# Layer 3: the per-row reciprocal-deviation factors for nodes and edges moved from SBUF tensors to two PSUM banks

A Trainium2 kernel in raw Bass, reviewed for correctness before it was run.

## The reference

~~~python
import numpy as np
import jax
import jax.numpy as jnp
def _softmax(x, axis=-1):
    return jax.nn.softmax(x, axis=axis)
def _gelu(x):
    return jax.nn.gelu(x, approximate=True)
def _silu(x):
    return jax.nn.silu(x)
def _sigmoid(x):
    return jax.nn.sigmoid(x)
def _layernorm(x, axis=-1, eps=1e-05):
    m = jnp.mean(x, axis=axis, keepdims=True)
    v = jnp.var(x, axis=axis, keepdims=True)
    return (x - m) / jnp.sqrt(v + eps)
def _scatter_add(tgt, idx, src, axis=0):
    return tgt.at[idx].add(src)
def _segment_sum(src, seg, n):
    return jax.ops.segment_sum(src, seg, n)
kernel_name = 'mk_gnn_resnorm_d4_gnn_r64_39b743'
def setup_inputs(seed: int=0):
    np.random.seed(seed)
    _w = jnp.asarray
    def _rec_inputs():
        import jax
        import jax.numpy as jnp
        _gk = jax.random.key(seed)
        x = -0.000202 + 1 * jax.random.normal(jax.random.fold_in(_gk, 1), (50000, 128), jnp.float32)
        src = jax.random.randint(jax.random.fold_in(_gk, 2), (25000,), 0, 50000, jnp.int32)
        dst = jnp.minimum((50000 * jax.random.uniform(jax.random.fold_in(_gk, 3), (25000,)) ** 2.0).astype(jnp.int32), 49999)
        _o = jnp.argsort(dst, stable=True)
        src = src[_o]
        dst = dst[_o]
        edge_weight = 0.000937891 + 0.999965 * jax.random.normal(jax.random.fold_in(_gk, 13), (25000,), jnp.float32)
        edge_weight1 = 0.000614103 + 0.999867 * jax.random.normal(jax.random.fold_in(_gk, 14), (25000, 1), jnp.float32)
        return (x, src, dst, edge_weight, edge_weight1)
    x, src, dst, edge_weight, edge_weight1 = _rec_inputs()
    def _L0_gnn_setup():
        import jax, jax.numpy as jnp
        import numpy as np
        N_NODES = 50000
        NEG_SLOPE = 0.01
        def leaky_relu(x):
            return jnp.where(x >= 0, x, NEG_SLOPE * x)
        key = jax.random.key(seed)
        ks = jax.random.split(key, 6)
        n_edges = 12500
        in_dim, out_dim = (128, 128)
        nf = jax.random.normal(ks[0], (N_NODES, in_dim), dtype=jnp.float32)
        traj = jax.random.normal(ks[1], (n_edges,), dtype=jnp.float32)
        src = jax.random.randint(ks[2], (n_edges,), 0, N_NODES)
        dst = jax.random.randint(ks[3], (n_edges,), 0, N_NODES)
        W_edge = jax.random.normal(ks[4], (2 * in_dim + 1, out_dim), dtype=jnp.float32) / np.sqrt(2 * in_dim + 1)
        b_edge = jnp.zeros((out_dim,), dtype=jnp.float32)
        W_node = jax.random.normal(ks[5], (out_dim + in_dim, out_dim), dtype=jnp.float32) / np.sqrt(out_dim + in_dim)
        b_node = jnp.zeros((out_dim,), dtype=jnp.float32)
        return {'nf': nf, 'traj': traj, 'src': src, 'dst': dst, 'W_edge': W_edge, 'b_edge': b_edge, 'W_node': W_node, 'b_node': b_node}
    _L0_gnn_all = _L0_gnn_setup()
    _L0_gnn_in = {k: v for k, v in _L0_gnn_all.items() if k in ('W_edge', 'b_edge', 'W_node', 'b_node')}
    del _L0_gnn_all
    def _L1_gnn_setup():
        import jax, jax.numpy as jnp
        import numpy as np
        import math
        HEADS = 8
        CH = 16
        SCALE = 1.0 / math.sqrt(CH)
        def _transformer_conv(x, src, dst, qw, qb, kw, kb, vw, vb, sw, sb):
            N = x.shape[0]
            q = (x @ qw + qb).reshape(N, HEADS, CH)
            k = (x @ kw + kb).reshape(N, HEADS, CH)
            v = (x @ vw + vb).reshape(N, HEADS, CH)
            alpha = jnp.sum(q[dst] * k[src], axis=-1) * SCALE
            m = jax.ops.segment_max(alpha, dst, num_segments=N)
            a = jnp.exp(alpha - m[dst])
            denom = jax.ops.segment_sum(a, dst, num_segments=N)
            a = a / denom[dst]
            msg = v[src] * a[:, :, None]
            out = jax.ops.segment_sum(msg, dst, num_segments=N).reshape(N, HEADS * CH)
            return out + x @ sw + sb
        key = jax.random.key(seed)
        ks = jax.random.split(key, 16)
        N, E, IN = (50000, 12500, 128)
        D = HEADS * CH
        def lin(k, fi, fo):
            return jax.random.normal(k, (fi, fo), jnp.float32) / math.sqrt(fi)
        inp = {'x': jax.random.normal(ks[0], (N, IN), jnp.float32), 'edge_index': jax.random.randint(ks[1], (2, E), 0, N, dtype=jnp.int64), 'edge_attr': jax.random.normal(ks[2], (E, 1), jnp.float32), 'q_w0': lin(ks[3], IN, D), 'q_b0': jnp.zeros((D,), jnp.float32), 'k_w0': lin(ks[4], IN, D), 'k_b0': jnp.zeros((D,), jnp.float32), 'v_w0': lin(ks[5], IN, D), 'v_b0': jnp.zeros((D,), jnp.float32), 's_w0': lin(ks[6], IN, D), 's_b0': jnp.zeros((D,), jnp.float32), 'q_w1': lin(ks[7], D, D), 'q_b1': jnp.zeros((D,), jnp.float32), 'k_w1': lin(ks[8], D, D), 'k_b1': jnp.zeros((D,), jnp.float32), 'v_w1': lin(ks[9], D, D), 'v_b1': jnp.zeros((D,), jnp.float32), 's_w1': lin(ks[10], D, D), 's_b1': jnp.zeros((D,), jnp.float32)}
        return inp
    _L1_gnn_all = _L1_gnn_setup()
    _L1_gnn_in = {k: v for k, v in _L1_gnn_all.items() if k in ('q_w0', 'q_b0', 'k_w0', 'k_b0', 'v_w0', 'v_b0', 's_w0', 's_b0', 'q_w1', 'q_b1', 'k_w1', 'k_b1', 'v_w1', 'v_b1', 's_w1', 's_b1')}
    del _L1_gnn_all
    def _L2_gnn_setup():
        import jax, jax.numpy as jnp
        import numpy as np
        N = 100000
        E = 12500
        D = 128
        H = 4
        C = D // H
        EDGE_DIM = 1
        NEG_SLOPE = 0.2
        LN_EPS = 1e-05
        key = jax.random.key(seed)
        ks = jax.random.split(key, 12)
        s = 0.05
        return {'x': jax.random.normal(ks[0], (N, D), jnp.float32), 'edge_index': jax.random.randint(ks[1], (2, E), 0, N, jnp.int32), 'edge_attr': jax.random.uniform(ks[2], (E, EDGE_DIM), jnp.float32), 'W_l': jax.random.normal(ks[3], (D, H * C), jnp.float32) * s, 'b_l': jnp.zeros((H * C,), jnp.float32), 'W_r': jax.random.normal(ks[4], (D, H * C), jnp.float32) * s, 'b_r': jnp.zeros((H * C,), jnp.float32), 'W_e': jax.random.normal(ks[5], (EDGE_DIM, H * C), jnp.float32) * s, 'att': jax.random.normal(ks[6], (H, C), jnp.float32) * s, 'bias': jnp.zeros((H * C,), jnp.float32), 'ln_w': jnp.ones((D,), jnp.float32), 'ln_b': jnp.zeros((D,), jnp.float32)}
    _L2_gnn_all = _L2_gnn_setup()
    _L2_gnn_in = {k: v for k, v in _L2_gnn_all.items() if k in ('W_l', 'b_l', 'W_r', 'b_r', 'W_e', 'att', 'bias', 'ln_w', 'ln_b')}
    del _L2_gnn_all
    def _L3_gnn_setup():
        import jax, jax.numpy as jnp
        import numpy as np
        N_NODES = 50000
        N_EDGES = 12500
        D = 128
        key = jax.random.key(seed)
        k1, k2, k3, k4 = jax.random.split(key, 4)
        x = jax.random.normal(k1, (N_NODES, D), dtype=jnp.float32)
        src = jax.random.randint(k2, (N_EDGES,), 0, N_NODES, dtype=jnp.int64)
        dst = jax.random.randint(k3, (N_EDGES,), 0, N_NODES, dtype=jnp.int64)
        W = jax.random.normal(k4, (D, D), dtype=jnp.float32) * (1.0 / np.sqrt(D))
        return {'x': x, 'src': src, 'dst': dst, 'W': W}
    _L3_gnn_all = _L3_gnn_setup()
    _L3_gnn_in = {k: v for k, v in _L3_gnn_all.items() if k in ('W',)}
    del _L3_gnn_all
    return {'x': x, 'src': src, 'dst': dst, 'edge_weight': edge_weight, 'edge_weight1': edge_weight1, 'L0_gnn_W_edge': _L0_gnn_in['W_edge'], 'L0_gnn_b_edge': _L0_gnn_in['b_edge'], 'L0_gnn_W_node': _L0_gnn_in['W_node'], 'L0_gnn_b_node': _L0_gnn_in['b_node'], 'L1_gnn_q_w0': _L1_gnn_in['q_w0'], 'L1_gnn_q_b0': _L1_gnn_in['q_b0'], 'L1_gnn_k_w0': _L1_gnn_in['k_w0'], 'L1_gnn_k_b0': _L1_gnn_in['k_b0'], 'L1_gnn_v_w0': _L1_gnn_in['v_w0'], 'L1_gnn_v_b0': _L1_gnn_in['v_b0'], 'L1_gnn_s_w0': _L1_gnn_in['s_w0'], 'L1_gnn_s_b0': _L1_gnn_in['s_b0'], 'L1_gnn_q_w1': _L1_gnn_in['q_w1'], 'L1_gnn_q_b1': _L1_gnn_in['q_b1'], 'L1_gnn_k_w1': _L1_gnn_in['k_w1'], 'L1_gnn_k_b1': _L1_gnn_in['k_b1'], 'L1_gnn_v_w1': _L1_gnn_in['v_w1'], 'L1_gnn_v_b1': _L1_gnn_in['v_b1'], 'L1_gnn_s_w1': _L1_gnn_in['s_w1'], 'L1_gnn_s_b1': _L1_gnn_in['s_b1'], 'L2_gnn_W_l': _L2_gnn_in['W_l'], 'L2_gnn_b_l': _L2_gnn_in['b_l'], 'L2_gnn_W_r': _L2_gnn_in['W_r'], 'L2_gnn_b_r': _L2_gnn_in['b_r'], 'L2_gnn_W_e': _L2_gnn_in['W_e'], 'L2_gnn_att': _L2_gnn_in['att'], 'L2_gnn_bias': _L2_gnn_in['bias'], 'L2_gnn_ln_w': _L2_gnn_in['ln_w'], 'L2_gnn_ln_b': _L2_gnn_in['ln_b'], 'L3_gnn_W': _L3_gnn_in['W']}
def reference(x, src, dst, edge_weight, edge_weight1, L0_gnn_W_edge, L0_gnn_b_edge, L0_gnn_W_node, L0_gnn_b_node, L1_gnn_q_w0, L1_gnn_q_b0, L1_gnn_k_w0, L1_gnn_k_b0, L1_gnn_v_w0, L1_gnn_v_b0, L1_gnn_s_w0, L1_gnn_s_b0, L1_gnn_q_w1, L1_gnn_q_b1, L1_gnn_k_w1, L1_gnn_k_b1, L1_gnn_v_w1, L1_gnn_v_b1, L1_gnn_s_w1, L1_gnn_s_b1, L2_gnn_W_l, L2_gnn_b_l, L2_gnn_W_r, L2_gnn_b_r, L2_gnn_W_e, L2_gnn_att, L2_gnn_bias, L2_gnn_ln_w, L2_gnn_ln_b, L3_gnn_W):
    import jax
    import jax.numpy as jnp
    def _L0_gnn_ref(nf, traj, src, dst, W_edge, b_edge, W_node, b_node):
        import jax, jax.numpy as jnp
        import numpy as np
        N_NODES = 50000
        NEG_SLOPE = 0.01
        def leaky_relu(x):
            return jnp.where(x >= 0, x, NEG_SLOPE * x)
        ef = jnp.concatenate([nf[src], nf[dst], traj[:, None]], axis=-1)
        msg = leaky_relu(ef @ W_edge + b_edge)
        red_msg = jax.ops.segment_sum(msg, dst, num_segments=N_NODES)
        in_feat = jnp.concatenate([nf, red_msg], axis=-1)
        out_nf = leaky_relu(in_feat @ W_node + b_node)
        return out_nf
    def _L1_gnn_ref(x, edge_index, edge_attr, q_w0, q_b0, k_w0, k_b0, v_w0, v_b0, s_w0, s_b0, q_w1, q_b1, k_w1, k_b1, v_w1, v_b1, s_w1, s_b1):
        import jax, jax.numpy as jnp
        import numpy as np
        import math
        HEADS = 8
        CH = 16
        SCALE = 1.0 / math.sqrt(CH)
        def _transformer_conv(x, src, dst, qw, qb, kw, kb, vw, vb, sw, sb):
            N = x.shape[0]
            q = (x @ qw + qb).reshape(N, HEADS, CH)
            k = (x @ kw + kb).reshape(N, HEADS, CH)
            v = (x @ vw + vb).reshape(N, HEADS, CH)
            alpha = jnp.sum(q[dst] * k[src], axis=-1) * SCALE
            m = jax.ops.segment_max(alpha, dst, num_segments=N)
            a = jnp.exp(alpha - m[dst])
            denom = jax.ops.segment_sum(a, dst, num_segments=N)
            a = a / denom[dst]
            msg = v[src] * a[:, :, None]
            out = jax.ops.segment_sum(msg, dst, num_segments=N).reshape(N, HEADS * CH)
            return out + x @ sw + sb
        src, dst = (edge_index[0], edge_index[1])
        h = _transformer_conv(x, src, dst, q_w0, q_b0, k_w0, k_b0, v_w0, v_b0, s_w0, s_b0)
        h = jax.nn.relu(h)
        h = _transformer_conv(h, src, dst, q_w1, q_b1, k_w1, k_b1, v_w1, v_b1, s_w1, s_b1)
        return h
    def _L2_gnn_ref(x, edge_index, edge_attr, W_l, b_l, W_r, b_r, W_e, att, bias, ln_w, ln_b):
        import jax, jax.numpy as jnp
        import numpy as np
        N = 100000
        E = 12500
        D = 128
        H = 4
        C = D // H
        EDGE_DIM = 1
        NEG_SLOPE = 0.2
        LN_EPS = 1e-05
        n = x.shape[0]
        loops = jnp.arange(n, dtype=edge_index.dtype)
        src = jnp.concatenate([edge_index[0], loops])
        tgt = jnp.concatenate([edge_index[1], loops])
        ea = jnp.concatenate([edge_attr, jnp.broadcast_to(edge_attr.mean(0), (n, edge_attr.shape[1]))], axis=0)
        x_l = (x @ W_l + b_l).reshape(n, H, C)
        x_r = (x @ W_r + b_r).reshape(n, H, C)
        e_emb = (ea @ W_e).reshape(-1, H, C)
        x_j = x_l[src]
        m = jax.nn.leaky_relu(x_j + x_r[tgt] + e_emb, NEG_SLOPE)
        logits = jnp.einsum('ehc,hc->eh', m, att)
        lmax = jax.ops.segment_max(logits, tgt, num_segments=n)
        lmax = jnp.where(jnp.isfinite(lmax), lmax, 0.0)
        ex = jnp.exp(logits - lmax[tgt])
        den = jax.ops.segment_sum(ex, tgt, num_segments=n)
        alpha = ex / (den[tgt] + 1e-16)
        out = jax.ops.segment_sum(alpha[..., None] * x_j, tgt, num_segments=n)
        out = out.reshape(n, H * C) + bias
        out = jax.nn.gelu(out, approximate=False)
        h = out + x
        mu = jnp.mean(h, axis=-1, keepdims=True)
        var = jnp.mean((h - mu) ** 2, axis=-1, keepdims=True)
        return (h - mu) * jax.lax.rsqrt(var + LN_EPS) * ln_w + ln_b
    def _L3_gnn_ref(x, src, dst, W):
        import jax, jax.numpy as jnp
        import numpy as np
        N_NODES = 50000
        N_EDGES = 12500
        D = 128
        h_in = x
        agg = jax.ops.segment_sum(x[src], dst, num_segments=N_NODES)
        h = agg @ W.T
        h = jax.nn.relu(h)
        h = h + h_in
        return h
    edge_index = jnp.stack([src, dst])
    x = _layernorm(x + _L0_gnn_ref(x, edge_weight, src, dst, L0_gnn_W_edge, L0_gnn_b_edge, L0_gnn_W_node, L0_gnn_b_node), axis=-1)
    x = _layernorm(x + _L1_gnn_ref(x, edge_index, edge_weight1, L1_gnn_q_w0, L1_gnn_q_b0, L1_gnn_k_w0, L1_gnn_k_b0, L1_gnn_v_w0, L1_gnn_v_b0, L1_gnn_s_w0, L1_gnn_s_b0, L1_gnn_q_w1, L1_gnn_q_b1, L1_gnn_k_w1, L1_gnn_k_b1, L1_gnn_v_w1, L1_gnn_v_b1, L1_gnn_s_w1, L1_gnn_s_b1), axis=-1)
    x = _layernorm(x + _L2_gnn_ref(x, edge_index, edge_weight1, L2_gnn_W_l, L2_gnn_b_l, L2_gnn_W_r, L2_gnn_b_r, L2_gnn_W_e, L2_gnn_att, L2_gnn_bias, L2_gnn_ln_w, L2_gnn_ln_b), axis=-1)
    x = _layernorm(x + _L3_gnn_ref(x, src, dst, L3_gnn_W), axis=-1)
    return x
_drawn_inputs = setup_inputs
def setup_inputs(seed=0):
    import zlib
    import numpy as np
    out = dict(_drawn_inputs(seed))
    spreads = {'L0_gnn_b_edge': (0.0, 0.362),
     'L0_gnn_b_node': (0.0, 0.1),
     'L1_gnn_q_b0': (0.0, 0.8),
     'L1_gnn_k_b0': (0.0, 0.8),
     'L1_gnn_v_b0': (0.0, 0.275),
     'L1_gnn_s_b0': (0.0, 0.1),
     'L1_gnn_q_b1': (0.0, 0.8),
     'L1_gnn_k_b1': (0.0, 0.8),
     'L1_gnn_v_b1': (0.0, 0.1),
     'L1_gnn_s_b1': (0.0, 0.1),
     'L2_gnn_b_l': (0.0, 0.1),
     'L2_gnn_b_r': (0.0, 0.8),
     'L2_gnn_bias': (0.0, 0.1),
     'L2_gnn_ln_w': (1.0, 0.2),
     'L2_gnn_ln_b': (0.0, 0.1)}
    factors = {'edge_weight': 5.431,
     'edge_weight1': 8.0,
     'L2_gnn_W_r': 8.0,
     'L2_gnn_W_e': 8.0,
     'L2_gnn_att': 8.0}
    for name, (base, spread) in spreads.items():
        noise = np.random.default_rng([zlib.crc32(name.encode()), seed]).standard_normal(out[name].shape)
        drawn = base * np.exp(spread * noise) if base else spread * noise
        out[name] = jnp.asarray(drawn.astype(out[name].dtype))
    for name, factor in factors.items():
        out[name] = (out[name] * factor).astype(out[name].dtype)
    return out
~~~

## The kernel before

This version passed the check below.

Parts that the change does not touch are left out, as marked.

~~~python
from contextlib import ExitStack
import concourse.bass as bass
from concourse import mybir
from concourse.alu_op_type import AluOpType as ALU
F32 = mybir.dt.float32
BF16 = mybir.dt.bfloat16
I32 = mybir.dt.int32
U8 = mybir.dt.uint8
ACT = mybir.ActivationFunctionType
AX_X = mybir.AxisListType.X
P = 128
NODES, EDGES = 50000, 25000
TILE = 512
STEPS = 49
EDGE_ROWS = STEPS * TILE
NODE_ROWS = 2 * STEPS * TILE
TABLE_ROWS = NODE_ROWS + EDGE_ROWS
COLS = EDGE_ROWS // P
HALF = COLS // 2
FAR = float(2 ** 100)
EPS = 1e-5
DEN_EPS = 1e-16
LN_EXP = "natural_log_exp_and_others"
ROUND = 6
ROW_SLOTS, EARLY_TILES = 3, 12
# ... lines 26 to 35 left out
class Step:
# ... lines 37 to 41 left out
    def group(self, lag):
# ... lines 43 to 45 left out
        return g, (0 if self.tile(lag) else 2), (3 if self.tile(lag + 1) else 2)
# ... lines 47 to 72 left out
def setup(nc, io, h):
    with ExitStack() as ctx:
        ctx.enter_context(nc.cleanup_on_exit())
        sem = lambda name: nc.alloc_semaphore("i_" + name)
        sb = lambda name, shape, dt=F32: ctx.enter_context(nc.sbuf_tensor("i_" + name, shape, dt))
        bank = lambda name: ctx.enter_context(nc.psum_tensor("i_" + name, [P, TILE], F32))
# ... lines 79 to 101 left out
        turned_rows = sb("turned_rows", [P, COLS])
        psw, psm, psr, psc, psy = (bank(n) for n in ("psw", "psm", "psr", "psc", "psy"))
        psb = [bank(f"psb{k}") for k in range(2)]
        src_landed = [sem(f"src_landed{s}") for s in range(src_slots)]
        (indexed, loaded, numbered, chain, rows_zero, src1_ready, up_ready, masks_ready, masks_stored, conts_landed,
# ... lines 107 to 391 left out
def layer0(nc, io, h):
    with ExitStack() as ctx:
        ctx.enter_context(nc.cleanup_on_exit())
        sem = lambda name: nc.alloc_semaphore("e_" + name)
        sb = lambda name, shape, dt=F32: ctx.enter_context(nc.sbuf_tensor(name, shape, dt))
        ps = lambda name, banks: ctx.enter_context(nc.psum_tensor(name, [P, banks, TILE], F32))
# ... lines 398 to 420 left out
        def _(pool):
            def step(t):
                n = t.tile(0).n
# ... lines 424 to 434 left out
        def _(sp):
# ... lines 436 to 439 left out
            def step(t):
                now, (g, a, b) = t.tile(0), t.group(4)
# ... lines 442 to 457 left out
        def _(pe):
# ... lines 459 to 473 left out
            def step(t):
                soon, now, last, old = t.tile(-1), t.tile(0), t.tile(1), t.tile(2)
# ... lines 476 to 519 left out
        def _(act):
# ... lines 521 to 525 left out
            def step(t):
                soon, now, last, old = t.tile(-1), t.tile(0), t.tile(1), t.tile(2)
# ... lines 528 to 569 left out
        def _(dve):
            nc.vector.memset(erow[:, :, :], 0.0).then_inc(erow_zero, 1)
            def step(t):
                now, last, old = t.tile(0), t.tile(1), t.tile(2)
# ... lines 574 to 642 left out
def conv(nc, io, h, layer):
    with ExitStack() as ctx:
        ctx.enter_context(nc.cleanup_on_exit())
        tag = f"c{layer}_"
        sem = lambda name: nc.alloc_semaphore(tag + name)
        sb = lambda name, shape, dt=F32: ctx.enter_context(nc.sbuf_tensor(tag + name, shape, dt))
        bank = lambda name: ctx.enter_context(nc.psum_tensor(tag + name, [P, TILE], F32))
# ... lines 650 to 672 left out
        var, lnv, rstd = sb("var", [P, 2, 12]), sb("lnv", [P, 12]), sb("rstd", [P, 2, 12])
        psT = [bank(f"psT{k}") for k in range(2)]
        psQ, psV, psA = bank("psQ"), bank("psV"), bank("psA")
        psE = [bank(f"psE{k}") for k in range(3)]
        far_landed, src_landed, dst_landed, node_landed, x1n_landed, x1e_landed, node_stored, edge_stored = [
            [sem(f"{n}{s}") for s in range(2)] for n in
# ... lines 679 to 692 left out
        def _(pool):
# ... lines 694 to 697 left out
            def step(t):
                now = t.tile(0)
# ... lines 700 to 705 left out
        def _(sp):
# ... lines 707 to 712 left out
            def step(t):
                now, last, (g, a, b) = t.tile(0), t.tile(1), t.group(2)
                soon = t.tile(-1)
# ... lines 716 to 746 left out
                old = t.tile(3)
# ... lines 748 to 753 left out
        def _(pe):
# ... lines 755 to 793 left out
            def step_spread(t):
                now, old, soon = t.tile(0), t.tile(2), t.tile(-1)
# ... lines 796 to 821 left out
            def step(t):
                now, last = t.tile(0), t.tile(1)
# ... lines 824 to 842 left out
        def _(act):
# ... lines 844 to 860 left out
            def step(t):
                now, last, old, (g, a, b) = t.tile(0), t.tile(1), t.tile(2), t.group(1)
# ... lines 863 to 922 left out
        def _(dve):
# ... lines 924 to 937 left out
            def add_x1(t, g, k):
                now, old = t.tile(0), t.tile(2)
# ... lines 940 to 947 left out
            def step(t):
                now, last, (g, a, b) = t.tile(0), t.tile(1), t.group(1)
# ... lines 950 to 973 left out
                soon = t.tile(-1)
# ... lines 975 to 1023 left out
def layer2(nc, io, h):
    with ExitStack() as ctx:
        ctx.enter_context(nc.cleanup_on_exit())
        sem = lambda name: nc.alloc_semaphore("g_" + name)
        sb = lambda name, shape, dt=F32: ctx.enter_context(nc.sbuf_tensor("g_" + name, shape, dt))
        ps = lambda name, banks: ctx.enter_context(nc.psum_tensor("g_" + name, [P, banks, TILE], F32))
# ... lines 1030 to 1034 left out
        logits = nc.dram_tensor("logits", (runs, 2, heads, runs * TILE), F32, kind="Internal").ap()
        shares = nc.dram_tensor("shares", (runs, 3, heads, runs * TILE), F32, kind="Internal").ap()
# ... lines 1037 to 1091 left out
        def _(pool):
            def step(t):
                now = t.tile(0)
# ... lines 1095 to 1373 left out
                link(nc.vector.scalar_tensor_tensor(out=own[:, :], in0=far_at(s), scalar=FAR, in1=packed[:, 1, :],
                                                    op0=ALU.add, op1=ALU.subtract, reverse1=True))
                link(nc.vector.tensor_tensor(top[:, :], packed[:, 0, :], own[:, :], ALU.max))
                wait(dve, m_rows, s)
                nc.vector.tensor_tensor_scan(m_here[:, :], far_at(s), top[:, :], -FAR, ALU.add,
                                             ALU.max).then_inc(top_done, 1)
            def maximum_between_chunks(s):
                dve.wait_ge(m_rows, s + 1)
                link(nc.vector.tensor_copy(m_row[:, :, 1:chunks + 1],
                                           psA[0:1, 0, 0:P].rearrange("o (h c) -> o h c", h=heads)))
                flat = lambda x: x.rearrange("o h c -> o (h c)")
                link(nc.vector.tensor_tensor_scan(flat(m_in[:, :, :]), flat(reach_row[:, s, :, :]), flat(m_row[:, :, :]),
                                                  -FAR, ALU.add, ALU.max))
                nc.vector.tensor_copy(m_line[:, :].rearrange("o (h c) -> o h c", h=heads),
                                      m_in[:, :, 0:chunks]).then_inc(m_lined, 1)
                link(nc.vector.tensor_copy(m_row[:, :, 0:1], m_in[:, :, chunks:chunks + 1]))
            def exponents(s):
                dve.wait_ge(m_cols, s + 1)
                wait(dve, shares_stored, 16 * s)
                link(nc.vector.tensor_copy(m[:, 0:1], psA[:, 0, P:P + 1]))
                link(nc.vector.scalar_tensor_tensor(out=m[:, 1:chunk + 1], in0=reach[:, s, :], scalar=m[:, 0:1],
                                                    in1=m_here[:, :], op0=ALU.add, op1=ALU.max))
                link(nc.vector.tensor_tensor(drop[:, :], m[:, 0:chunk], m[:, 1:chunk + 1], ALU.subtract))
                nc.vector.tensor_tensor(expo[:, 1, :], packed[:, 0, :], m[:, 1:chunk + 1], ALU.subtract)
                link(nc.vector.tensor_tensor(expo[:, 2, :], own[:, :], m[:, 1:chunk + 1], ALU.subtract))
                nc.vector.scalar_tensor_tensor(out=expo[:, 0, :], in0=drop[:, :], scalar=0.0, in1=far_at(s),
                                               op0=ALU.min, op1=ALU.add).then_inc(args_ready, 1)
            def running_sum(s):
                dve.wait_ge(exps_ready, s + 1)
                wait(dve, d_rows, s)
                link(nc.vector.tensor_tensor(both[:, :], expo[:, 1, :], expo[:, 2, :], ALU.add))
                link(nc.vector.tensor_tensor_scan(c_here[:, :], expo[:, 0, :], zeros[:, :], 1.0, ALU.mult, ALU.add))
                nc.vector.tensor_tensor_scan(d_here[:, :], expo[:, 0, :], both[:, :], 0.0, ALU.mult,
                                             ALU.add).then_inc(sums_done, 1)
            def sum_between_chunks(s):
                dve.wait_ge(d_rows, s + 1)
                link(nc.vector.tensor_copy(d_row[:, :, :, 1:chunks + 1],
                                           psA[0:1, 0, 0:2 * P].rearrange("o (k h c) -> o k h c", k=2, h=heads)))
                flat = lambda x: x.rearrange("o h c -> o (h c)")
                link(nc.vector.tensor_tensor_scan(flat(d_in[:, :, :]), flat(d_row[:, 0, :, :]), flat(d_row[:, 1, :, :]),
                                                  0.0, ALU.mult, ALU.add))
                nc.vector.tensor_copy(d_line[:, :].rearrange("o (h c) -> o h c", h=heads),
                                      d_in[:, :, 0:chunks]).then_inc(d_lined, 1)
                link(nc.vector.tensor_copy(d_row[:, 1, :, 0:1], d_in[:, :, chunks:chunks + 1]))
            def weights(s):
                dve.wait_ge(d_cols, s + 1)
                link(nc.vector.tensor_copy(den[:, 0:1], psA[:, 0, 2 * P:2 * P + 1]))
                link(nc.vector.scalar_tensor_tensor(out=den[:, 1:chunk + 1], in0=c_here[:, :], scalar=den[:, 0:1],
                                                    in1=d_here[:, :], op0=ALU.mult, op1=ALU.add))
                link(nc.vector.tensor_scalar(den[:, :], den[:, :], DEN_EPS, None, ALU.add))
                link(nc.vector.reciprocal(rden[:, :], den[:, 1:chunk + 1]))
                link(nc.vector.tensor_tensor(expo[:, 0, :], expo[:, 0, :], den[:, 0:chunk], ALU.mult))
                nc.vector.tensor_tensor(expo[:, :, :], expo[:, :, :],
                                        rden[:, :].rearrange("p (o j) -> p o j", o=1).to_broadcast([P, 3, chunk]),
                                        ALU.mult).then_inc(shares_ready, 1)
            nc.vector.memset(att_a[:, :], 0.0)
            nc.vector.memset(att_s[:, :], 0.0)
            nc.vector.memset(zeros[:, :], 0.0)
            nc.vector.memset(ones[:, :], 1.0)
            nc.vector.memset(m_row[:, :, :], -FAR)
            nc.vector.memset(d_row[:, :, :, :], 0.0)
            link(nc.vector.memset(reach_row[:, :, :, :], -FAR))
            every_head = h.att_m[:, :].rearrange("p (h f) -> p h f", h=heads)[:, :, 0]
            nc.vector.tensor_copy(att_a[:, 0:heads], every_head)
            nc.vector.tensor_copy(att_s[:, 32:32 + heads], every_head).then_inc(att_ready, 1)
            dve.wait_ge(far_landed, 16 * heads)
            for s in range(runs):
                nc.vector.tensor_tensor_scan(reach[:, s, :], far_at(s), zeros[:, :], 0.0, ALU.add,
                                             ALU.min).then_inc(reach_ready, 1)
            dve.wait_ge(reach_turned, 1)
            for s in range(runs):
                nc.vector.tensor_copy(reach_row[:, s, :, 1:chunks + 1],
                                      psT[0:1, s // 4, P * (s % 4):P * (s % 4 + 1)].rearrange(
                                          "o (h c) -> o h c", h=heads)).then_inc(reach_kept, 1)
            dve.wait_ge(reach_kept, runs)
            for c in range(ends):
                now = is_tile(c)
                d, e0, e1, e2 = c - behind, c - lag, c - 1 - lag, c - 2 - lag
                g1, g2 = d - 1, d - 2
                s1, s2 = run_at(c, runs + 1), run_at(c, runs + 2)
                (a, b), (a2, b2) = blocks_of(g1), blocks_of(g2)
                if s1 is not None:
                    running_maximum(s1)
                if is_tile(e0):
                    v = values[:, e0 % ring, :, :]
                    dve.wait_ge(share_landed[e0 % 2], 64 * (e0 // 2 + 1))
                    nc.vector.tensor_tensor(v, v, share[:, e0 % 2, 1:3, :], ALU.mult).then_inc(weighed, 1)
                if is_tile(e2):
                    dve.wait_ge(rstd1_ready, g2 + 1)
                    wait(dve, n1e_turned, e2)
                    scaled(n1[:, 2:3, :], pre1[:, 2:3, :], rstd1[:, 8:12], 1, n1e_ready)
                if s2 is not None:
                    running_sum(s2)
                if is_tile(e0):
                    v = values[:, e0 % ring, :, :]
                    dve.wait_ge(weighed, e0 + 1)
                    nc.vector.tensor_tensor(v[:, 0, :], v[:, 0, :], v[:, 1, :], ALU.add).then_inc(summed, 1)
                if is_tile(g1):
                    wait(dve, n1n_ready, g1)
                    wait(dve, sq1_ready, g1)
                    dve.wait_ge(en_ready, g1 + 1)
                    dve.wait_ge(node_landed[g1 % 4], 16 * (g1 // 4 + 1))
                    nc.vector.tensor_tensor(pre1[:, 0:2, :], psP[:, :, :], xn[:, g1 % 4, :, :],
                                            ALU.add).then_inc(pre1n_ready, 1)
                if is_tile(e1):
                    wait(dve, n1e_ready, e1)
                    wait(dve, sq1_ready, g1)
                    dve.wait_ge(ee_ready, e1 + 1)
                    dve.wait_ge(x2e_landed[e1 % 4], 16 * (e1 // 4 + 1))
                    nc.vector.tensor_tensor(pre1[:, 2, :], psU[:, 0, :], x2e[:, e1 % 4, :],
                                            ALU.add).then_inc(pre1e_ready, 1)
                if is_tile(e0):
                    v = values[:, e0 % ring, :, :]
                    dve.wait_ge(summed, e0 + 1)
                    wait(dve, ge_ready, e0 - 1)
                    nc.vector.tensor_tensor_scan(agg[:, e0 % 2, :], share[:, e0 % 2, 0, :], v[:, 0, :],
                                                 0.0 if e0 == 0 else agg[:, 1 - e0 % 2, TILE - 1:TILE],
                                                 ALU.mult, ALU.add).then_inc(agg_ready, 1)
                if now:
                    dve.wait_ge(v_kept, c + 1)
                    dve.wait_ge(ew_landed[c % 2], 16 * (c // 2 + 1))
                    wait(dve, z_added, c)
                    nc.vector.scalar_tensor_tensor(out=zw[:, :], in0=ew[:, c % 2, :], scalar=h.col("w_e"),
                                                   in1=values[:, c % ring, 0, :], op0=ALU.mult,
                                                   op1=ALU.add).then_inc(zw_ready, 1)
                if s1 is not None:
                    maximum_between_chunks(s1)
                if now:
                    dve.wait_ge(z_ready, c + 1)
                    dve.wait_ge(v_kept, c + 1)
                    wait(dve, zsl_ready, c)
                    nc.vector.scalar_tensor_tensor(out=low[:, :], in0=psZ[:, 0, :], scalar=h.b_self[:, :],
                                                   in1=values[:, c % ring, 1, :], op0=ALU.add,
                                                   op1=ALU.add).then_inc(low_ready, 1)
                    dve.wait_ge(z_ready, c + 1)
                    dve.wait_ge(zw_ready, c + 1)
                    wait(dve, zl_ready, c)
                    nc.vector.scalar_tensor_tensor(out=z[:, :], in0=psZ[:, 0, :], scalar=h.col("b_r"), in1=zw[:, :],
                                                   op0=ALU.add, op1=ALU.add).then_inc(z_added, 1)
                if s2 is not None:
                    sum_between_chunks(s2)
                if s1 is not None:
                    exponents(s1)
                if is_tile(g2):
                    wait(dve, node_stored[g2 % 2], 16 * (g2 // 2))
                    dve.wait_ge(fn_ready, g2 + 1)
                    nc.vector.tensor_tensor(pre2[:, g2 % 2, 0:2, :], psP[:, :, :], xn[:, g2 % 4, :, :],
                                            ALU.add).then_inc(pre2n_ready, 1)
                if is_group(g1):
                    dve.wait_ge(sq1_ready, g1 + 1)
                    wait(dve, lnv1_ready, g1)
                    sums(var1[:, 4 * a:4 * b], sq1[:, a:b, :], var1_ready)
                if now:
                    dve.wait_ge(low_ready, c + 1)
                    wait(dve, a_ready, c)
                    nc.vector.scalar_tensor_tensor(out=zsl[:, :], in0=low[:, :], scalar=0.2, in1=low[:, :],
                                                   op0=ALU.mult, op1=ALU.max).then_inc(zsl_ready, 1)
                    dve.wait_ge(z_added, c + 1)
                    wait(dve, a_ready, c)
                    nc.vector.scalar_tensor_tensor(out=zl[:, :], in0=z[:, :], scalar=0.2, in1=z[:, :],
                                                   op0=ALU.mult, op1=ALU.max).then_inc(zl_ready, 1)
                if s2 is not None:
                    weights(s2)
                if is_tile(e2):
                    wait(dve, edge_stored[e2 % 2], 16 * (e2 // 2))
                    dve.wait_ge(fe_ready, e2 + 1)
                    nc.vector.tensor_tensor(pre2[:, g2 % 2, 2, :], psU[:, 0, :], x2e[:, e2 % 4, :],
                                            ALU.add).then_inc(pre2e_ready, 1)
def layer3(nc, io, h):
    with ExitStack() as ctx:
        ctx.enter_context(nc.cleanup_on_exit())
        sem = lambda name: nc.alloc_semaphore("f_" + name)
        sb = lambda name, shape, dt=F32: ctx.enter_context(nc.sbuf_tensor("f_" + name, shape, dt))
        bank = lambda name: ctx.enter_context(nc.psum_tensor("f_" + name, [P, TILE], F32))
        table = io["x3"]
        in_slots, cont_slots, pair_slots = 8, 4, 4
        pairs = (STEPS + 1) // 2
        rows = sb("rows", [P, STEPS, TILE])
        x3r, cont = sb("x3r", [P, in_slots, TILE]), sb("cont", [P, cont_slots, TILE], U8)
        xn, sqn = sb("xn", [P, pair_slots, 2, 2, TILE]), sb("sqn", [P, 2, 2, TILE])
        varn, lnvn, rstdn = (sb(n, [P, 16]) for n in ("varn", "lnvn", "rstdn"))
        sqe, vare, lnve, rstde = sb("sqe", [P, 2, TILE]), sb("vare", [P, 8]), sb("lnve", [P, 8]), sb("rstde", [P, 8])
        red, reluT = sb("red", [P, 2, TILE]), sb("reluT", [P, 2, TILE])
        sq, var, lnv, rstd = sb("sq", [P, TILE]), sb("var", [P, 4]), sb("lnv", [P, 4]), sb("rstd", [P, 4])
        psT, psY, psE = ([bank(f"{n}{k}") for k in range(2)] for n in ("psT", "psY", "psE"))
        x3_landed = [sem(f"x3_landed{s}") for s in range(in_slots)]
        src_landed = [sem(f"src_landed{s}") for s in range(in_slots)]
        cont_landed = [sem(f"cont_landed{s}") for s in range(cont_slots)]
        pair_landed, pair_stored = [[sem(f"{n}{s}") for s in range(pair_slots)] for n in ("pair_landed", "pair_stored")]
        (scattered, sqn_ready, varn_ready, lnvn_ready, rstdn_ready, x4_ready, sqe_ready, vare_ready, lnve_ready,
         rstde_ready, xs_ready, xr_ready, turned, red_ready, y_ready, relu_ready, e_ready, pre_ready, sq_ready,
         var_ready, lnv_ready, rstd_ready, out_ready) = map(sem, (
             "scattered", "sqn_ready", "varn_ready", "lnvn_ready", "rstdn_ready", "x4_ready", "sqe_ready", "vare_ready",
             "lnve_ready", "rstde_ready", "xs_ready", "xr_ready", "turned", "red_ready", "y_ready", "relu_ready",
             "e_ready", "pre_ready", "sq_ready", "var_ready", "lnv_ready", "rstd_ready", "out_ready"))
        block = ctx.enter_context(nc.Block())
        ends = STEPS + 7
        is_pair = lambda k: 0 <= k < pairs
        per_row = lambda columns, n: columns.rearrange("p (b o) -> p b o", o=1).to_broadcast([P, n, P])
        def tiles_of(k):
            return 2 if 2 * k + 1 < STEPS else 1
        def flat(ap):
            return ap.rearrange("p t b n -> p (t b n)")
        def stores_of(s):
            return 16 * sum(tiles_of(k) for k in range(s, pairs, pair_slots))
        def loads_to(k):
            return 16 * sum(tiles_of(i) for i in range(k % pair_slots, k + 1, pair_slots))
        @block.gpsimd
        def _(pool):
            for n in range(STEPS):
                wait(pool, src_landed[n % in_slots], 64 * (n // in_slots))
                for j in range(4):
                    pool.indirect_dma_start(out=quarters(rows[:, n, :])[j], out_offset=None, in_=table,
                                            in_offset=edge_index(h.src_row, n, j)).then_inc(src_landed[n % in_slots], 16)
            for s in range(pair_slots):
                pool.wait_ge(pair_stored[s], stores_of(s))
            for n in range(STEPS):
                pool.wait_ge(out_ready, n + 1)
                for j in range(4):
                    pool.indirect_dma_start(out=io["out"], out_offset=edge_index(h.end_i, n, j),
                                            in_=quarters(rows[:, n, :])[j], in_offset=None,
                                            bounds_check=NODE_ROWS - 1, oob_is_err=False).then_inc(scattered, 16)
            pool.wait_ge(scattered, 64 * STEPS)
        @block.sync
        def _(sp):
            def load_pair(k):
                s = k % pair_slots
                wait(sp, pair_stored[s], 16 * 2 * (k // pair_slots))
                for t in range(tiles_of(k)):
                    sp.dma_start(xn[:, s, t, :, :], node_rows(table, 2 * k + t)).then_inc(pair_landed[s], 16)
            def load_edges(n):
                s = n % in_slots
                wait(sp, sq_ready, n - in_slots + 1)
                wait(sp, out_ready, n - in_slots + 1)
                sp.dma_start(by_row(x3r[:, s, :]), edge_rows(table, n)).then_inc(x3_landed[s], 16)
                wait(sp, red_ready, n - cont_slots + 1)
                sp.dma_start(cont[:, n % cont_slots, :], h.cont_flat[:, n * TILE:(n + 1) * TILE].to_broadcast([P, TILE])
                             ).then_inc(cont_landed[n % cont_slots], 16)
            load_pair(0)
            load_edges(0)
            for c in range(STEPS + 1):
                if is_pair(c + 1):
                    load_pair(c + 1)
                if c + 1 < STEPS:
                    load_edges(c + 1)
                if is_pair(c - 1):
                    s = (c - 1) % pair_slots
                    sp.wait_ge(x4_ready, c)
                    for t in range(tiles_of(c - 1)):
                        sp.dma_start(node_rows(io["out"], 2 * (c - 1) + t), xn[:, s, t, :, :]).then_inc(pair_stored[s], 16)
            for s in range(pair_slots):
                sp.wait_ge(pair_stored[s], stores_of(s))
        @block.tensor
        def _(pe):
            for c in range(ends):
                e1, e2, e3 = c - 1, c - 2, c - 3
                if is_tile(e1):
                    pe.wait_ge(xs_ready, e1 + 1)
                    wait(pe, red_ready, e1 - 1)
                    for o, x in zip(quarters(psT[e1 % 2]), quarters(rows[:, e1, :])):
                        ins = nc.tensor.transpose(o, x, h.w["ident"][:, :])
                    ins.then_inc(turned, 1)
                if is_tile(e2):
                    pe.wait_ge(red_ready, e2 + 1)
                    wait(pe, relu_ready, e2 - 1)
                    nc.tensor.matmul(psY[e2 % 2][:, :], h.w["w3t"][:, :], red[:, e2 % 2, :],
                                     start=True, stop=True).then_inc(y_ready, 1)
                if is_tile(e3):
                    pe.wait_ge(relu_ready, e3 + 1)
                    wait(pe, pre_ready, e3 - 1)
                    for o, x in zip(quarters(psE[e3 % 2]), quarters(reluT[:, e3 % 2, :])):
                        ins = nc.tensor.matmul(o, x, h.w["center"][:, :], start=True, stop=True)
                    ins.then_inc(e_ready, 1)
        @block.scalar
        def _(act):
            nc.scalar.preload_act_table_set(LN_EXP)
            for c in range(ends):
                e0, e1, e3, e5, e6 = c, c - 1, c - 3, c - 5, c - 6
                if is_tile(e0):
                    s = e0 % in_slots
                    act.wait_ge(src_landed[s], 64 * (e0 // in_slots + 1))
                    act.wait_ge(x3_landed[s], 16 * (e0 // in_slots + 1))
                    wait(act, vare_ready, e0)
                    nc.scalar.activation(sqe[:, 0, :], rows[:, e0, :], ACT.Square)
                    nc.scalar.activation(sqe[:, 1, :], x3r[:, s, :], ACT.Square).then_inc(sqe_ready, 1)
                if is_pair(c):
                    s, n = c % pair_slots, tiles_of(c)
                    act.wait_ge(pair_landed[s], loads_to(c))
                    wait(act, varn_ready, c)
                    nc.scalar.activation(flat(sqn[:, 0:n, :, :]), flat(xn[:, s, 0:n, :, :]),
                                         ACT.Square).then_inc(sqn_ready, 1)
                if is_tile(e1):
                    act.wait_ge(vare_ready, e1 + 1)
                    nc.scalar.activation(lnve[:, :], vare[:, :], ACT.Ln, bias=h.eps[:, :],
                                         scale=1.0 / P).then_inc(lnve_ready, 1)
                    act.wait_ge(lnve_ready, e1 + 1)
                    wait(act, xr_ready, e1)
                    nc.scalar.activation(rstde[:, :], lnve[:, :], ACT.Exp, scale=-0.5).then_inc(rstde_ready, 1)
                if is_pair(c - 1):
                    n = 8 * tiles_of(c - 1)
                    act.wait_ge(varn_ready, c)
                    nc.scalar.activation(lnvn[:, 0:n], varn[:, 0:n], ACT.Ln, bias=h.eps4[:, :],
                                         scale=(1.0 + EPS / 4) / P).then_inc(lnvn_ready, 1)
                    act.wait_ge(lnvn_ready, c)
                    wait(act, x4_ready, c - 1)
                    nc.scalar.activation(rstdn[:, 0:n], lnvn[:, 0:n], ACT.Exp, scale=-0.5).then_inc(rstdn_ready, 1)
                if is_tile(e3):
                    act.wait_ge(y_ready, e3 + 1)
                    wait(act, e_ready, e3 - 1)
                    nc.scalar.activation(reluT[:, e3 % 2, :], psY[e3 % 2][:, :], ACT.Relu).then_inc(relu_ready, 1)
                if is_tile(e5):
                    act.wait_ge(pre_ready, e5 + 1)
                    wait(act, var_ready, e5)
                    nc.scalar.activation(sq[:, :], x3r[:, e5 % in_slots, :], ACT.Square).then_inc(sq_ready, 1)
                if is_tile(e6):
                    act.wait_ge(var_ready, e6 + 1)
                    nc.scalar.activation(lnv[:, :], var[:, :], ACT.Ln, bias=h.eps[:, :],
                                         scale=1.0 / P).then_inc(lnv_ready, 1)
                    act.wait_ge(lnv_ready, e6 + 1)
                    wait(act, out_ready, e6)
                    nc.scalar.activation(rstd[:, :], lnv[:, :], ACT.Exp, scale=-0.5).then_inc(rstd_ready, 1)
        @block.vector
        def _(dve):
            for c in range(ends):
                e1, e2, e4, e6 = c - 1, c - 2, c - 4, c - 6
                if is_tile(e1):
                    dve.wait_ge(sqe_ready, e1 + 1)
                    wait(dve, lnve_ready, e1)
                    nc.vector.tensor_reduce(vare[:, :], by_row(sqe[:, :, :].rearrange("p t n -> p (t n)")),
                                            AX_X, ALU.add).then_inc(vare_ready, 1)
                if is_pair(c - 1):
                    n = tiles_of(c - 1)
                    dve.wait_ge(sqn_ready, c)
                    wait(dve, lnvn_ready, c - 1)
                    nc.vector.tensor_reduce(varn[:, 0:8 * n], by_row(flat(sqn[:, 0:n, :, :])), AX_X,
                                            ALU.add).then_inc(varn_ready, 1)
                if is_tile(e6):
                    dve.wait_ge(sq_ready, e6 + 1)
                    wait(dve, lnv_ready, e6)
                    nc.vector.tensor_reduce(var[:, :], by_row(sq[:, :]), AX_X, ALU.add).then_inc(var_ready, 1)
                if is_tile(e2):
                    dve.wait_ge(turned, e2 + 1)
                    dve.wait_ge(cont_landed[e2 % cont_slots], 16 * (e2 // cont_slots + 1))
                    wait(dve, y_ready, e2 - 1)
                    wait(dve, red_ready, e2)
                    nc.vector.tensor_tensor_scan(red[:, e2 % 2, :], cont[:, e2 % cont_slots, :], psT[e2 % 2][:, :],
                                                 0.0 if e2 == 0 else red[:, 1 - e2 % 2, TILE - 1:TILE],
                                                 ALU.mult, ALU.add).then_inc(red_ready, 1)
                if is_tile(e1):
                    s = e1 % in_slots
                    dve.wait_ge(rstde_ready, e1 + 1)
                    nc.vector.tensor_tensor(by_row(rows[:, e1, :]), by_row(rows[:, e1, :]), per_row(rstde[:, 0:4], 4),
                                            ALU.mult).then_inc(xs_ready, 1)
                    nc.vector.scalar_tensor_tensor(out=by_row(x3r[:, s, :]), in0=by_row(x3r[:, s, :]), scalar=2.0,
                                                   in1=per_row(rstde[:, 4:8], 4), op0=ALU.mult,
                                                   op1=ALU.mult).then_inc(xr_ready, 1)
                if is_pair(c - 1):
                    s, n = (c - 1) % pair_slots, tiles_of(c - 1)
                    dve.wait_ge(rstdn_ready, c)
                    nc.vector.tensor_tensor(by_row(flat(xn[:, s, 0:n, :, :])), by_row(flat(xn[:, s, 0:n, :, :])),
                                            per_row(rstdn[:, 0:8 * n], 8 * n), ALU.mult).then_inc(x4_ready, 1)
                if is_tile(e4):
                    s = e4 % in_slots
                    dve.wait_ge(e_ready, e4 + 1)
                    dve.wait_ge(xr_ready, e4 + 1)
                    nc.vector.tensor_tensor(x3r[:, s, :], psE[e4 % 2][:, :], x3r[:, s, :], ALU.add).then_inc(pre_ready, 1)
# ... lines 1740 to 1744 left out
def build(nc, io):
    with ExitStack() as ctx:
        sb = lambda name, shape, dt=F32: ctx.enter_context(nc.sbuf_tensor(name, shape, dt))
# ... lines 1748 to 1765 left out
        io["x1b"] = nc.dram_tensor("table_x1b", (NODE_ROWS, P), F32, kind="Internal").ap()
        h.src1_flat = nc.dram_tensor("src1_flat", (1, EDGE_ROWS), F32, kind="Internal").ap()
        h.last_flat = nc.dram_tensor("last_flat", (1, COLS), I32, kind="Internal").ap()
        h.cont_flat = nc.dram_tensor("cont_flat", (1, EDGE_ROWS), U8, kind="Internal").ap()
        with nc.sbuf_tensor("cont", [P, EDGE_ROWS], U8) as h.cont:
            with ExitStack() as early:
                early.enter_context(nc.cleanup_on_exit())
                h.xd0 = early.enter_context(nc.sbuf_tensor("xd0", [P, EARLY_TILES, TILE], F32))
                h.xs0 = early.enter_context(nc.sbuf_tensor("xs0", [P, ROW_SLOTS, TILE], F32))
                h.xd0_landed = [nc.alloc_semaphore(f"xd0_landed{s}") for s in range(EARLY_TILES)]
                h.xs0_landed = [nc.alloc_semaphore(f"xs0_landed{s}") for s in range(ROW_SLOTS)]
                setup(nc, io, h)
                layer0(nc, io, h)
        with nc.sbuf_tensor("far", [P, EDGE_ROWS], BF16) as h.far:
# ... lines 1780 to 1829 left out
def program(nc, shapes, kinds=None):
    io = {n: nc.dram_tensor(f"in_{n}", s, t, kind="ExternalInput").ap() for n, (s, t) in shapes.items()}
    for name in ("x1", "h1", "x2", "x3"):
        io[name] = nc.dram_tensor(f"table_{name}", (TABLE_ROWS, P), F32, kind=kinds or "Internal").ap()
    io["far"] = nc.dram_tensor("far_row", (1, EDGE_ROWS), BF16, kind="Internal").ap()
    io["row_of"] = nc.dram_tensor("row_of", (NODE_ROWS, 1), I32, kind=kinds or "Internal").ap()
    io["out"] = nc.dram_tensor("out", (NODE_ROWS, P), F32, kind="ExternalOutput").ap()
# ... lines 1837 to 1846 left out
~~~

## The change

The last layer normalises node rows and edge rows with factors that the Scalar engine computes as `Exp(-0.5 * Ln(...))` and the Vector engine multiplies in. This version keeps those factors, `rstdn` and `rstde`, in two PSUM banks that layer 3 did not use, so that the Scalar engine writes to the memory it sits closer to. `node_factors` and `edge_factors` each take a full bank, and `rstdn` and `rstde` become views of their first 16 and 8 columns. The instruction stream, the semaphores and the arithmetic stay as they were.

~~~diff
--- before.py
+++ after.py
@@ -1550,13 +1550,15 @@
         pairs = (STEPS + 1) // 2
         rows = sb("rows", [P, STEPS, TILE])
         x3r, cont = sb("x3r", [P, in_slots, TILE]), sb("cont", [P, cont_slots, TILE], U8)
         xn, sqn = sb("xn", [P, pair_slots, 2, 2, TILE]), sb("sqn", [P, 2, 2, TILE])
-        varn, lnvn, rstdn = (sb(n, [P, 16]) for n in ("varn", "lnvn", "rstdn"))
-        sqe, vare, lnve, rstde = sb("sqe", [P, 2, TILE]), sb("vare", [P, 8]), sb("lnve", [P, 8]), sb("rstde", [P, 8])
+        varn, lnvn = (sb(n, [P, 16]) for n in ("varn", "lnvn"))
+        sqe, vare, lnve = sb("sqe", [P, 2, TILE]), sb("vare", [P, 8]), sb("lnve", [P, 8])
         red, reluT = sb("red", [P, 2, TILE]), sb("reluT", [P, 2, TILE])
         sq, var, lnv, rstd = sb("sq", [P, TILE]), sb("var", [P, 4]), sb("lnv", [P, 4]), sb("rstd", [P, 4])
         psT, psY, psE = ([bank(f"{n}{k}") for k in range(2)] for n in ("psT", "psY", "psE"))
+        node_factors, edge_factors = bank("node_factors"), bank("edge_factors")
+        rstdn, rstde = node_factors[:, 0:16], edge_factors[:, 0:8]
         x3_landed = [sem(f"x3_landed{s}") for s in range(in_slots)]
         src_landed = [sem(f"src_landed{s}") for s in range(in_slots)]
         cont_landed = [sem(f"cont_landed{s}") for s in range(cont_slots)]
         pair_landed, pair_stored = [[sem(f"{n}{s}") for s in range(pair_slots)] for n in ("pair_landed", "pair_stored")]
~~~

## The check

The check is the build for the chip, then a run in the instruction-level simulator with its race detector on. The run must end, and the outputs must be finite and agree with the reference within bounds. The ways it can end:

A. it passes
B. a data race: two accesses to the same memory (SBUF, PSUM or DRAM) that nothing orders, a PSUM bank conflict among them
C. a semaphore race: a wait that different increments can meet, or an increment or clear that is not ordered with a wait and can change what the wait sees
D. deadlock or hang: instructions wait on each other for ever, whether the build finds the cycle, the simulator stops, or the run times out
E. NaN or inf turns up in an output or on the way
F. wrong values: finite, but they differ from the reference by more than the check allows
G. a read of memory that was never written or still holds another tile's data, or an access out of bounds
H. the build refuses the kernel: no space, an operand or instruction that the hardware rules do not allow, or a check of the builder such as low-precision accumulation
I. the chip stops the program with an error

## The review, before the run

**PSUM space.** `psT`, `psY` and `psE` take two `[P, TILE]` F32 tensors each. That is 512 × 4 bytes = 2 KiB, one bank apiece, so six banks. The two new ones make eight, which is all of PSUM. The remaining question is whether an outer scope holds a bank. `conv` allocates `psT` × 2, `psQ`, `psV`, `psA` and `psE` × 3, also eight, and it builds in the version that passed. Each layer releases its banks through its own `ExitStack`. The eight fit, unless a left-out line of `build` allocates PSUM around `layer3` alone.

**`edge_factors` bank, ACT write against DVE read.** This place deserves the least trust, because a bank now has two engines on it and any overlap is a collision, disjoint columns included.
- The only writer is the `Exp` into `rstde[:, :]`, after `wait(act, xr_ready, e1)`.
- The readers are the two DVE multiplies, with `rstde[:, 0:4]` and `rstde[:, 4:8]`, after `dve.wait_ge(rstde_ready, e1 + 1)`.
- For tile 5, ACT waits for `xr_ready` ≥ 5, which tile 4's second multiply supplies. The first multiply of tile 4 is earlier in the same in-order DVE queue, so both reads are over.
- DVE then waits for `rstde_ready` ≥ 6, which is raised on completion of the write itself.
- The order therefore covers the whole bank, not only the columns, and holds for all 49 tiles.

**`node_factors` bank.** ACT writes `rstdn[:, 0:n]` after `wait(act, x4_ready, c - 1)`. DVE reads after `dve.wait_ge(rstdn_ready, c)` and raises `x4_ready` on that same multiply. At c = 5 (pair 4) ACT needs 4, the count after pair 3. This is a strict alternation over 25 pairs.

**Across the two banks.** ACT may write `rstde` while DVE reads `rstdn`, or the reverse. They are separate full banks, so this is not a conflict. Placing both views in one bank would have been one, since no wait orders the two families against each other.

**TensorE.** Its outputs go only to `psT`, `psY` and `psE`. A `start=True` clears written-bits only in its own bank. The factors are never accumulated by a matmul, so the state of the bits has no effect on them.

**Operand rules.**
- The PSUM page of the Trainium skill limits a Vector instruction to one PSUM tensor input. Each of the three multiplies has `rows`, `x3r` or `xn` in SBUF as in0 and the factor as in1, so each has exactly one.
- ACT writes F32 to PSUM, which meets the 4-byte write rule.
- No DMA or GpSimd instruction touches `rstdn` or `rstde`.
- `tensor_tensor_scan` in this layer already takes `psT` as its second input, so a PSUM in1 is not new to the Vector code.

**Views and shapes.** `node_factors[:, 0:16]` is an access pattern, sliced again as `rstdn[:, 0:n]`. The kernel already slices access patterns, for instance `h.cont_flat[:, ...]` on an `.ap()`. `per_row` gives `[P, 4, 128]`, or `[P, 8 * n, 128]` with n of 1 or 2, with a zero step inside, as before. The source step along the factors is still one element.

**Unwritten reads.** `rstde` is written in full, eight columns, before either half is read. For the last pair, k = 24, `tiles_of` gives 1, so eight columns are written and `8 * n` = 8 are read.

**Semaphores and deadlock.** No wait or increment changed, so neither the counts nor the cycle structure can differ from the passing version.

**SBUF.** Two small tensors, 64 and 32 bytes per partition, disappear. Later addresses can only move down by multiples of 32 bytes, so alignment holds.

**Numerics.** The factors remain F32 and the Vector arithmetic is the same, so the values should be identical.

**Left-out lines.** The tail of layer 3's Vector block presumably uses `rstd`, which stays in SBUF and is untouched. Even a use of `rstde` there would see the same shape.

Chances: A 94%, B 2%, C 0.5%, D 0.5%, E 0.5%, F 0.5%, G 0.5%, H 1%, I 0.5%.

Forecast: A

## The result

The version passed the check. It also gave the right result on a Trainium2 chip.

## An earlier try

An earlier version of this change failed with a data race:

~~~text
PsumBankConflict: PSUM bank conflict (core 0): Activation WRITE(f_edge_factors) and the earlier DVE READ(f_edge_factors) both use PSUM bank 7, partitions 0-31, and nothing orders them: the earlier instruction is DVE instruction #2972 and engine Activation is only synchronized with DVE instructions through #2969. Two engines may not access one 2048-byte PSUM bank within the same 32-partition quadrant at the same time, reads included and whether or not their bytes overlap (here partitions 0-127 on DVE and 0-127 on Activation): the bank is one single-ported RAM per partition and the hardware does not arbitrate. On trn2 the NEFF runs to completion and NRT reports TRAINIUM_NC_ERROR_TYPE_PSUM_COLLISION (NRT_EXEC_COMPLETED_WITH_ERR, code 1004), a colliding read can return corrupted data and a colliding Activation or DVE write is mostly dropped; measured for every pairing of a PE write, an Activation read or write and a DVE read or write in one block, clean across quadrants and across banks. Order the two with a semaphore wait, or put them on different banks. (neuron-cc's scheduler fences such pairs, in a pass concourse does not run; Tile serializes the accesses to each PSUM bank.)
[cut]
~~~

From that version to this one:

~~~diff
--- before.py
+++ after.py
@@ -1548,22 +1548,22 @@
         table = io["x3"]
         in_slots, cont_slots, pair_slots = 8, 4, 4
         pairs = (STEPS + 1) // 2
         rows = sb("rows", [P, STEPS, TILE])
         x3r, cont = sb("x3r", [P, in_slots, TILE]), sb("cont", [P, cont_slots, TILE], U8)
         xn, sqn = sb("xn", [P, pair_slots, 2, 2, TILE]), sb("sqn", [P, 2, 2, TILE])
         varn, lnvn = (sb(n, [P, 16]) for n in ("varn", "lnvn"))
         sqe, vare, lnve = sb("sqe", [P, 2, TILE]), sb("vare", [P, 8]), sb("lnve", [P, 8])
         red, reluT = sb("red", [P, 2, TILE]), sb("reluT", [P, 2, TILE])
-        sq, var, lnv = sb("sq", [P, TILE]), sb("var", [P, 4]), sb("lnv", [P, 4])
+        sq, var, lnv, rstd = sb("sq", [P, TILE]), sb("var", [P, 4]), sb("lnv", [P, 4]), sb("rstd", [P, 4])
         psT, psY, psE = ([bank(f"{n}{k}") for k in range(2)] for n in ("psT", "psY", "psE"))
         node_factors, edge_factors = bank("node_factors"), bank("edge_factors")
-        rstdn, rstde, rstd = node_factors[:, 0:16], edge_factors[:, 0:8], edge_factors[:, 8:12]
+        rstdn, rstde = node_factors[:, 0:16], edge_factors[:, 0:8]
         x3_landed = [sem(f"x3_landed{s}") for s in range(in_slots)]
         src_landed = [sem(f"src_landed{s}") for s in range(in_slots)]
         cont_landed = [sem(f"cont_landed{s}") for s in range(cont_slots)]
         pair_landed, pair_stored = [[sem(f"{n}{s}") for s in range(pair_slots)] for n in ("pair_landed", "pair_stored")]
         (scattered, sqn_ready, varn_ready, lnvn_ready, rstdn_ready, x4_ready, sqe_ready, vare_ready, lnve_ready,
          rstde_ready, xs_ready, xr_ready, turned, red_ready, y_ready, relu_ready, e_ready, pre_ready, sq_ready,
          var_ready, lnv_ready, rstd_ready, out_ready) = map(sem, (
              "scattered", "sqn_ready", "varn_ready", "lnvn_ready", "rstdn_ready", "x4_ready", "sqe_ready", "vare_ready",
              "lnve_ready", "rstde_ready", "xs_ready", "xr_ready", "turned", "red_ready", "y_ready", "relu_ready",
~~~

## Which parts matter

Each of these was run through the same check:

- the change without its part at lines 1554 to 1555 (from `varn, lnvn, rstdn = (sb(n, [P, 16]) for n in ("varn", "lnvn", "rstdn")`) of the kernel before: passed the check

## Why

**The bank that broke once.** The earlier try decides the riskiest place. It differed by one allocation: `rstd` was `edge_factors[:, 8:12]`, in the same bank as `rstde`. The simulator refused it with a `PsumBankConflict` between an Activation write and an earlier DVE read of `f_edge_factors`.

The code shows the gap. Take trip c = 6.
- Then e1 is 5 and e6 is 0. DVE runs in this order: the reductions into `vare` and `varn`, the reduction into `var` that raises `var_ready` to 1, the scan for tile 4, and the two multiplies that read `rstde` for tile 5.
- ACT writes `rstd` for tile 0 after `act.wait_ge(var_ready, e6 + 1)`, `act.wait_ge(lnv_ready, e6 + 1)` and `wait(act, out_ready, e6)`.
- The newest DVE instruction behind those waits is the `var` reduction, and the two multiplies come later. ACT could therefore write `rstd` while DVE read `rstde`.

The report says the read is #2972 and that ACT is synchronised through #2969, a distance of three. From the `var` reduction, the scan is one, the first multiply two and the second multiply three. This fits if waits are not numbered; the report does not name the trip or the line.

**Why `edge_factors` is safe now.** Its only writer in the printed code is the `Exp` into `rstde`, and its printed readers are the two multiplies.
- DVE reads only after `dve.wait_ge(rstde_ready, e1 + 1)`.
- ACT writes only after `wait(act, xr_ready, e1)`, which the second multiply of the tile before supplies.
- There is a second fence. `act.wait_ge(vare_ready, e1 + 1)` stands before the `Ln`, and the DVE reduction that raises it comes after all of the previous trip in DVE's queue. Dropping the `xr_ready` wait alone would therefore probably not open a race; not run.

**Why `node_factors` is safe.** ACT writes after `wait(act, x4_ready, c - 1)`, and DVE reads after `dve.wait_ge(rstdn_ready, c)`. The wait on `varn_ready` gives the same second fence.

**Why two banks and not one.** ACT writes `rstde` and then `rstdn` in one trip. Once `rstde_ready` has risen and the instructions ahead of them are done, DVE can run the `rstde` multiplies while ACT writes `rstdn`, because the newest DVE instruction behind that write's waits is the `varn` reduction of the same trip, which comes before those multiplies. In one bank this should be the same kind of conflict; not run.

**Space and operands.** `psT`, `psY` and `psE` take six banks and the new tensors two. The earlier try built and ran with `edge_factors` in bank 7, so eight banks fit. Each multiply has one PSUM input, within the limit on the Trainium skill's PSUM page. The writes are F32.

**The allocation lines.** With the part at lines 1554 to 1555 left out, the version still passed. Dropping the two SBUF tensors is tidying; correctness does not rest on it.

**Not settled.** No run shown measures speed. Lines 1740 to 1744 are not printed, so the reader of `rstd` is known only from its name and its semaphores.

## On a chip

The version also gave the right result on a Trainium2 chip. The simulator's race detector covers PSUM bank conflicts, as the earlier try shows; the chip run adds a right result on hardware, which by the Trainium skill's PSUM page neither arbitrates nor stalls there and where a collision can corrupt data. No speed on the chip is shown.

## The review in hindsight

The forecast was right. The deciding step was to treat each new bank as a whole: for `edge_factors` the order of the ACT write and the DVE reads "covers the whole bank, not only the columns", and the only families in the two banks are `rstde` and `rstdn`. It also noted that `rstd` "stays in SBUF", which is exactly the difference from the version that failed.

Two small points remain. The review rests on `xr_ready` and `x4_ready`, which do give the order; it does not mention that `vare_ready` and `varn_ready`, waited on before each `Ln`, already place the previous trip's DVE reads before the new write.

The second is an imprecision: for the same reason, "no wait orders the two families against each other" is too broad. The next `rstde` write is ordered after the previous trip's `rstdn` read through `vare_ready`; the open direction is an `rstdn` write against the `rstde` reads of the same trip. The conclusion that one shared bank would conflict still follows.

## What to carry to other kernels

When small SBUF tensors move into PSUM, group them by bank and check every pair of engines over the whole bank, disjoint columns included. Semaphores that order each tensor against its own reader need not order it against its neighbour in the bank: for each access, find the newest instruction of each other engine behind its waits, and see whether any access to that bank, read or write, comes after it without itself waiting for the first access. The earlier try failed and this version passed on one placement, `rstd` in or out of the `edge_factors` bank.
